# A change to a kernel

A Trainium2 kernel in raw Bass. Each change is traced through the code before it is run; then its result is given, and at the end why.

## The inputs

From the reference program:

~~~python
kernel_name = 'mk_gnn_resnorm_d4_gnn_r8_b9cd20'
~~~

The reference program's inputs, by name, type and shape:

~~~text
x: float32 [6250, 96]
src: int32 [106250]
dst: int32 [106250]
edge_attr_4: float32 [106250, 4]
edge_weight: float32 [106250]
L0_gnn_W1: float32 [96, 96]
L0_gnn_b1: float32 [96]
L0_gnn_W2: float32 [96, 96]
L0_gnn_b2: float32 [96]
L1_gnn_Wl1: float32 [96, 96]
L1_gnn_bl1: float32 [96]
L1_gnn_Wr1: float32 [96, 96]
L1_gnn_Wl2: float32 [96, 96]
L1_gnn_bl2: float32 [96]
L1_gnn_Wr2: float32 [96, 96]
L2_gnn_mlp_w: float32 [96, 192]
L2_gnn_mlp_b: float32 [96]
L3_gnn_W_node: float32 [96, 96]
L3_gnn_b_node: float32 [96]
L3_gnn_g_node: float32 [96]
L3_gnn_beta_node: float32 [96]
L3_gnn_W_edge: float32 [4, 96]
L3_gnn_b_edge: float32 [96]
L3_gnn_g_edge: float32 [96]
L3_gnn_beta_edge: float32 [96]
L3_gnn_W_msg: float32 [288, 96]
L3_gnn_b_msg: float32 [96]
L3_gnn_g_msg: float32 [96]
L3_gnn_beta_msg: float32 [96]
~~~

## The kernel

This version passes the check below. Parts that the changes do not touch are left out, as marked.

~~~python
import concourse.bass as bass
from concourse import mybir
from contextlib import ExitStack
def build(nc, x, pairs, weight_rows, edges, tails, mats_dram, rows_dram, bias_rows, cols, w_edge, out, N, E, F, FE):
    mats = list(mats_dram)
    fp32, bf16, fp16, i32 = mybir.dt.float32, mybir.dt.bfloat16, mybir.dt.float16, mybir.dt.int32
    ALU, ACT, AX = mybir.AluOpType, mybir.ActivationFunctionType, mybir.AxisListType
    P, U = 128, 8
    GE = P * U
    NG = -(-E // GE)
    NG += -NG % 4
    NT = NG * U
# ... lines 13 to 47 left out
    with ctx:
# ... lines 49 to 81 left out
        identb = sb("identb", [P, P], bf16)
# ... lines 83 to 109 left out
        msq = sb("msq", [F, 1])
# ... lines 111 to 191 left out
        R = [tail[:, t_at:t_at + F], R1]
# ... lines 193 to 199 left out
        ps67 = pb("ps67", [P, 8, P])
        ps6 = ps67[:, 0:4, :].rearrange("p b n -> p (b n)")
        ps7 = ps67[:, 4:8, :].rearrange("p b n -> p (b n)")
# ... lines 203 to 269 left out
        with nc.Block() as block:
            @block.vector
            def _(eng):
# ... lines 273 to 300 left out
                link(nc.vector.tensor_copy(identb[:, :], ident[:, :]))
# ... lines 302 to 313 left out
                link(nc.vector.tensor_copy(spread_in[0:NG, 0, :], tmin[0:NG, :].to_broadcast([NG, P])))
                link(nc.vector.tensor_copy(spread_in[0:NG, 1, :], tmax[0:NG, :].to_broadcast([NG, P])))
# ... lines 316 to 328 left out
                link(nc.vector.tensor_tensor(by_group, by_group, gathB.unsqueeze(2).to_broadcast([P, NGATH, U]), ALU.subtract))
# ... lines 330 to 332 left out
                link(nc.vector.tensor_tensor(dstrel[:, :, :], dstrel[:, :, :], grpB.unsqueeze(2).to_broadcast([P, NG, U]), ALU.subtract))
# ... lines 334 to 351 left out
                def to_bound(h):
                    return bound[0:NVT, h * HV:(h + 1) * HV].unsqueeze(2).to_broadcast([NVT, HV, P])
# ... lines 354 to 443 left out
            def _(eng):
                eng.dma_start(first_i, edges["dst"][0:1, :].to_broadcast([P, FT])).then_inc(s_first, 16)
# ... lines 446 to 525 left out
        def one_hot(eng, dest, g, offsets):
            return nc.vector.tensor_tensor(dest, offsets[:, :].unsqueeze(1).to_broadcast([P, U, P]),
                                           dstrel[:, bass.ds(g, 1), :].rearrange("p a u -> p (a u)").unsqueeze(2).to_broadcast([P, U, P]),
# ... lines 529 to 591 left out
        l_ps = [ps6[0:F + 1, P:2 * P], ps7[0:F + 1, P:2 * P]]
# ... lines 593 to 597 left out
        place_ps = [ps6[0:F + 1, 0:P], ps7[0:F + 1, 0:P]]
        turn_ps = ps67
        s1, v1 = [small[:, 16 + 8 * i:16 + 8 * i + CB] for i in range(2)], [small[:, 32 + 8 * i:32 + 8 * i + CB] for i in range(2)]
        def bc(ap):
            return ap.unsqueeze(2).to_broadcast([P, CB, F])
# ... lines 603 to 612 left out
        with nc.Block() as block:
# ... lines 614 to 833 left out
            def _(eng):
                S = strays(eng)
                eng.sem_inc(l_acc, 1)
                def keys(t):
                    if t % 4 == 0:
                        if t >= 12:
                            eng.wait_ge(built, t - 8)
                        nc.vector.tensor_tensor(srchot[(t // 4) % 3], iota_key[:, 0:P].unsqueeze(1).to_broadcast([P, 4, P]),
                                                slo_w[:, t:t + 4].unsqueeze(2).to_broadcast([P, 4, P]), ALU.is_equal)
# ... lines 843 to 845 left out
                def window_hots(piece):
                    a, b = (0, HALF) if piece == 0 else (HALF, NV * NVT)
                    nc.vector.tensor_tensor(hot[:, a * WN:b * WN].rearrange("p (v d) -> p v d", d=WN),
                                            iota0[:, 0:WN].unsqueeze(1).to_broadcast([P, b - a, WN]),
                                            relT[:, a:b].unsqueeze(2).to_broadcast([P, b - a, WN]), ALU.is_equal).then_inc(hot_up, 1)
                def gather_hots(r, k):
# ... lines 852 to 854 left out
                    nc.vector.tensor_tensor(gathot[kk % 2][:, :, :], iota_key[:, 0:P].unsqueeze(1).to_broadcast([P, U, P]),
                                            grel[:, k, :].unsqueeze(2).to_broadcast([P, U, P]), ALU.is_equal).then_inc(gathot_up, 1)
# ... lines 857 to 872 left out
                def stray_sums(r, n_next):
# ... lines 874 to 879 left out
                    with eng.Fori(0, S) as i:
# ... lines 881 to 884 left out
                        nc.vector.tensor_tensor(l_oh, iotak[:, :].unsqueeze(1).to_broadcast([P, U, P]),
                                                l_rel.unsqueeze(2).to_broadcast([P, U, P]), ALU.is_equal).then_inc(l_hot, 1)
# ... lines 887 to 963 left out
                def node_sums(r, c):
# ... lines 965 to 967 left out
                    add = bias_all[:, r - 1, :].unsqueeze(1).to_broadcast([P, CB, F])
# ... lines 969 to 1181 left out
        summed, acc_done, added = sem("summed"), sem("acc_done"), sem("added")
# ... lines 1183 to 1198 left out
        sum_ps = ps6[0:F, 0:P]
        ea_ps2 = ps7[0:KE, 0:P].bitcast(bf16).rearrange("p (h e) -> p h e", h=2)
# ... lines 1201 to 1234 left out
        with nc.Block() as block:
# ... lines 1236 to 1308 left out
            def _(eng):
# ... lines 1310 to 1324 left out
                link(nc.vector.tensor_copy(wwin, ps6[:, 0:NVW * NVT]))
# ... lines 1326 to 1339 left out
                def node_sums(c):
# ... lines 1341 to 1343 left out
                    link(nc.vector.tensor_tensor(RB[:, cb, :], ps23[:, 0:CB, 0:F], bias_bc[:, :].unsqueeze(1).to_broadcast([P, CB, F]), ALU.add))
# ... lines 1345 to 1368 left out
                def into_nodes(k, dense):
                    at = eng.value_load(group_base[0:1, WFIRST + k:WFIRST + k + 1], min_val=0, max_val=NP)
                    eng.wait_ge(summed, k + 1)
                    if k:
                        eng.wait_ge(acc_done, k)
                    if dense:
                        eng.wait_ge(added, dense)
                    nc.vector.tensor_tensor(aggT[:, bass.ds(at, WIN)], aggT[:, bass.ds(at, WIN)], sum_ps[:, 0:WIN], ALU.add).then_inc(acc_done, 1)
                def add_dense(m, groups):
                    eng.wait_ge(wapplied, m + 1)
                    if groups:
                        eng.wait_ge(acc_done, groups)
# ... lines 1381 to 1432 left out
            def _(eng):
# ... lines 1434 to 1436 left out
                for v in range(NVW):
                    last = nc.tensor.transpose(ps6[:, v * NVT:(v + 1) * NVT], wruns[0:NVT, v * P:(v + 1) * P], ident[0:NVT, 0:NVT])
# ... lines 1439 to 1478 left out
                def edge_rows(e):
# ... lines 1480 to 1483 left out
                    nc.tensor.transpose(ea_ps2[:, 0, :], ea_ring[e // EPC % 2][:, e % EPC, 0:KE], identb[:, :])
                    nc.tensor.transpose(ea_ps2[:, 1, :], ea_ring[e // EPC % 2][:, e % EPC, KE:2 * KE], identb[:, :]).then_inc(eaT_ps, 1)
# ... lines 1486 to 1492 left out
                def sums(k):
                    eng.wait_ge(gathot_up, HOT0 + k + 1)
                    if k:
                        eng.wait_ge(acc_done, k)
# ... lines 1497 to 1522 left out
                eng.wait_ge(acc_done, NWG)
# ... lines 1524 to 1583 left out
        with nc.Block() as block:
            @block.scalar
            def _(eng):
# ... lines 1587 to 1598 left out
                def node_features(c):
                    eng.wait_ge(p_mm, c + 3)
                    eng.sem_inc(loop_gate, 1)
                    nc.scalar.activation(rT[:, bass.ds(c * CW, 4 * P)], ps6[0:F, :], ACT.Relu, bias=cvec("b_node"))
                    nc.scalar.activation(rT[:, bass.ds(c * CW + 4 * P, CW - 4 * P)], ps7[0:F, 0:CW - 4 * P], ACT.Relu,
# ... lines 1604 to 1622 left out
            def _(eng):
                eng.sem_inc(p_T, 2)
                eng.sem_inc(p_mm, 2)
                edge_constants("tensor", eng)
                def transposes(c, r):
                    eng.wait_ge(p_in, c + 1)
                    eng.wait_ge(p_xT, c + 1)
                    for j in range(CB):
                        last = nc.tensor.transpose(ps01[0:F, j, :], nodes[r][:, j, :], ident[:, :])
                    last.then_inc(p_T, 1)
                def products(c, r):
                    eng.wait_ge(p_xT, c + 2)
                    eng.wait_ge(p_q, c + 1)
                    for j in range(CB):
                        last = nc.tensor.matmul(ps45[:, j, 0:F], nodesT[r][0:F, j * P:(j + 1) * P], mat("Wdst"), start=True, stop=True)
                    last.then_inc(p_qmm, 1)
                    eng.wait_ge(p_p, c + 1)
                    for j in range(CB):
                        last = nc.tensor.matmul(ps23[:, j, 0:F], nodesT[r][0:F, j * P:(j + 1) * P], mat("Wsrc"), start=True, stop=True)
                    last.then_inc(p_pmm, 1)
                    eng.wait_ge(p_r, c + 1)
                    nc.tensor.matmul(ps6[0:F, :], mat("Wnode"), nodesT[r][0:F, 0:4 * P], start=True, stop=True)
                    nc.tensor.matmul(ps7[0:F, 0:CW - 4 * P], mat("Wnode"), nodesT[r][0:F, 4 * P:CW], start=True, stop=True).then_inc(p_mm, 1)
                eng.wait_ge(bn_link, EDGE_LINKS)
                nc.tensor.matmul(ps45[:, 0, 0:F], ones_row[0:1, :], crow[0:1, :], start=True, stop=True).then_inc(p_crow, 1)
                eng.sem_inc(p_xT, 1)
                eng.sem_inc(p_r, 1)
                transposes(0, 0)
                with eng.Fori(0, NCH // 2) as i:
                    for d in range(2):
                        c, r = i * 2 + (1 + d), (1 + d) % 2
                        transposes(c, r)
                        products(c - 1, 1 - r)
                products(NCH - 1, 0)
            @block.vector
            def _(eng):
                edge_constants("vector", eng)
                nc.vector.memset(qpad, 0.0).then_inc(p_pad, 1)
                nc.vector.memset(spare[F:F + 2, :], 1.0).then_inc(p_pad, 1)
                eng.wait_ge(p_crow, 1)
                nc.vector.tensor_copy(bias_bc[:, :], ps45[:, 0, 0:F]).then_inc(p_q, 1)
                eng.wait_ge(p_q, 1)
                def chunk(c, r, stores):
                    hi, mid, lo = (qparts[r][:, :, part, :] for part in range(3))
                    link = Chain(eng, p_link, c * 4, 4)
                    eng.wait_ge(p_qmm, c + 1)
                    link(nc.vector.tensor_tensor(qf, ps45[:, 0:CB, 0:F], bias_bc[:, :].unsqueeze(1).to_broadcast([P, CB, F]), ALU.add))
                    eng.sem_inc(p_q, 1)
                    eng.wait_ge(m_q[r], stores * 16 + 16)
                    link(nc.vector.tensor_copy(hi, qf))
                    link(nc.vector.tensor_tensor(qf, qf, hi, ALU.subtract))
                    link(nc.vector.tensor_copy(mid, qf))
                    link.done()
                    nc.vector.tensor_tensor(lo, qf, mid, ALU.subtract).then_inc(p_split, 1)
                    eng.wait_ge(p_split, c + 1)
                chunk(0, 0, 0)
                with eng.Fori(0, NCH // 2) as i:
                    chunk(i * 2 + 1, 1, i)
                    chunk(i * 2 + 2, 0, i + 1)
            @block.sync
            def _(eng):
                eng.wait_ge(p_pad, 2)
                for r in range(2):
                    eng.dma_start(qtable[NP + r * (P // 2):NP + (r + 1) * (P // 2), :], qpad[r * (P // 2):(r + 1) * (P // 2), :]).then_inc(m_q[r], 16)
                def store(c, r):
                    eng.wait_ge(p_split, c + 1)
                    eng.dma_start(qtable[bass.ds(c * CW, CW), :].rearrange("(b p) f -> p b f", p=P), qst3[r]).then_inc(m_q[r], 16)
                    eng.wait_ge(p_p, c + 2)
                    eng.dma_start(table[bass.ds(c * CW, CW), :].rearrange("(b p) f -> p b f", p=P),
                                  TAB[:, bass.ds(c * CB, CB), :]).then_inc(p_tab, 16)
                store(0, 0)
                with eng.Fori(0, NCH // 2) as i:
                    store(i * 2 + 1, 1)
                    store(i * 2 + 2, 0)
                eng.wait_ge(p_tab, 16 * NCH)
                eng.wait_ge(m_q[0], 16 * (NCH // 2 + 1) + 16)
                eng.wait_ge(m_q[1], 16 * (NCH // 2) + 16)
        v_link = sem("v_link")
        assert NWG % NROW == 0
        MSG0 = NG + 24
# ... lines 1703 to 1708 stand in the diff
        h32, hsum = [tabf[:, r * UF:(r + 1) * UF] for r in range(2)], big3[:, 0:UF]
        sqbuf = [work[1 + r][:, 0:UF].rearrange("p (u f) -> p u f", f=F) for r in range(2)]
        UW = U * WIN
        oh32 = [o.rearrange("p (u n) -> p u n", n=WIN) for o in (
            flat(oh[0])[:, 0:UW], flat(oh[1])[:, 0:UW], *(tabf[:, 2 * UF + i * UW:2 * UF + (i + 1) * UW] for i in range(2)))]
        ohb = [tabf[:, 2 * UF + 2 * UW:2 * UF + 3 * UW].bitcast(bf16)[:, r * UW:(r + 1) * UW].rearrange("p (u n) -> p u n", n=WIN) for r in range(2)]
        ohT_sb = big2[0:WIN, :].bitcast(bf16)[:, 0:GE].rearrange("p (u e) -> p u e", e=P)
        ohT_ps = ps45[0:WIN, 0:4, :].rearrange("p b n -> p (b n)").bitcast(bf16).rearrange("p (u e) -> p u e", e=P)
        ea_ps = ps45[0:KE, 4, :].bitcast(bf16).rearrange("p (h e) -> p h e", h=2)
        with nc.Block() as block:
            @block.gpsimd
            def _(eng):
                K = passes(eng)
                with eng.Fori(0, K) as k:
                    for g in range(NG):
                        eng.wait_ge(q["hs"], k * NG + max(g - 1, 2))
                        eng.sem_inc(loop_gate, 1)
                        for u in range(U):
                            eng.indirect_dma_start(
                                out=rows[g % NROW][:, u, :], out_offset=None, in_=table[:, :],
                                in_offset=bass.IndirectOffsetOnAxis(ap=idx_all[:, g, u:u + 1], axis=0)).then_inc(gathered[g % NROW], 16)
            @block.sync
            def _(eng):
                K = passes(eng)
                eng.dma_start(spare[F:F + 1, 0:NP], degrow.rearrange("(a b) p -> a (b p)", a=1)).then_inc(f_deg, 16)
                eng.wait_ge(f_deg, 16)
                with eng.Fori(0, K) as k:
                    eng.wait_ge(q_pass, k + 1)
                    eng.sem_inc(loop_gate, 1)
                    for g in range(NG):
                        at = eng.value_load(basek_i[0:1, g:g + 1], min_val=0, max_val=NP)
                        eng.wait_ge(q["pre"], k * NG + g + 1)
                        eng.dma_start(qwin[g % 2][0:WIN, :], qtable[bass.ds(at, WIN), :]).then_inc(q_win[g % 2], 16)
            @block.scalar
            def _(eng):
                K = passes(eng)
                for c in range(NCH):
                    w = min(CW, N - c * CW)
                    nc.scalar.activation(work[1][0:F, 0:w], rT[:, c * CW:c * CW + w], ACT.Square, accum_out=bn[:, 16 + c:17 + c]).then_inc(f_stat, 1)
                    eng.wait_ge(f_stat, c + 1)
                batch_stddev(eng, 8, 1)
                eng.sem_inc(loop_gate, 1)
                with eng.Fori(0, K) as k:
                    def wait(name, g):
                        eng.wait_ge(q[name], k * NG + g + 3)
                    def operands(g, r):
                        wait("eaT", g)
                        nc.scalar.activation(eaT[r][:, :, :], ea_ps, ACT.Copy).then_inc(q["eaTs"], 1)
                    def features(g, r):
                        wait("er", g)
                        wait("pre", g - 1)
                        nc.scalar.activation(big[0:F, :], flat(ps01[0:F, :, :]), ACT.Relu, bias=cvec("b_edge")).then_inc(q["ers"], 1)
                    def messages(g, r):
                        wait("hs", g)
                        eng.wait_ge(summed, k * NG + MSG0 + g + 3)
                        nc.scalar.activation(h32[r], hsum, ACT.Relu).then_inc(q["relu"], 1)
                        wait("relu", g)
                        nc.scalar.activation(flat(sqbuf[r]), h32[r], ACT.Square).then_inc(q["sq"], 1)
                    def narrow_hots(g, s):
                        wait("oh", g)
                        wait("ohT", g - 2)
                        nc.scalar.activation(flat(ohb[s % 2]), flat(oh32[s]), ACT.Copy).then_inc(q["ohb"], 1)
                    for g in range(2):
                        narrow_hots(g, g)
                        operands(g, g)
                        features(g, g)
                    for g in range(NG):
                        messages(g, g % 2)
                        if g + 2 < NG:
                            narrow_hots(g + 2, (g + 2) % 4)
                            operands(g + 2, g % 2)
                            features(g + 2, g % 2)
            @block.vector
            def _(eng):
                K = passes(eng)
                for name in names:
                    eng.sem_inc(q[name], 2)
                eng.sem_inc(acc_done, MSG0 - NWG + 2)
                link = Chain(eng, k_link, 11, 4)
                start_phase(link, aggT)
                link(nc.vector.memset(msq[:, :], 0.0))
# ... lines 1790 to 1796 left out
                with eng.Fori(0, K) as k:
# ... lines 1798 to 1805 left out
                    def wait(name, g):
                        eng.wait_ge(q[name], k * NG + g + 3)
                    def hots(g, s, free=False):
                        if not free:
                            eng.wait_ge(summed, k * NG + MSG0 + (g + 1))
# ... lines 1811 to 1814 left out
                    def transposed(g, r):
                        wait("ohT", g)
                        wait("pre", g - 1)
                        nc.vector.tensor_copy(flat(ohT_sb), flat(ohT_ps)).then_inc(q["ohTs"], 1)
                    def add_rows(g):
                        wait("pre", g)
                        wait("relu", g - 1)
                        eng.wait_ge(gathered[g % NROW], k * (NG // NROW * 16 * U) + NWG // NROW * (16 * U) + (g // NROW + 1) * (16 * U))
                        nc.vector.tensor_tensor(hsum.rearrange("p (u f) -> p u f", f=F), ps23[:, :, 0:F], rows[g % NROW][:, :, :], ALU.add).then_inc(q["hs"], 1)
                    def accumulate_sums(g, r):
                        add = accumulate(eng, aggT, g, (ps6, ps7)[r][0:F, 0:WIN])
                        eng.wait_ge(summed, k * NG + MSG0 + g + 5)
                        eng.wait_ge(acc_done, k * NG + MSG0 + g + 2)
                        add().then_inc(acc_done, 1)
                        wait("msq", g - 1)
                        nc.vector.tensor_tensor(msq[:, :], msq[:, :], (ps6, ps7)[r][0:F, P:P + 1], ALU.add).then_inc(q["msq"], 1)
                    def step(g):
                        r = g % 2
                        add_rows(g)
                        if g + 2 < NG:
                            hots(g + 2, (g + 2) % 4, free=g < 2)
                        if g:
                            accumulate_sums(g - 1, 1 - r)
                        if g + 2 < NG:
                            transposed(g + 2, r)
                    hots(0, 0, free=True)
                    hots(1, 1, free=True)
                    transposed(0, 0)
                    transposed(1, 1)
                    for g in range(NG):
                        step(g)
                    accumulate_sums(NG - 1, 1)
                    eng.wait_ge(acc_done, k * NG + MSG0 + (NG + 2))
                    wait("msq", NG - 1)
                    end_pass(link)
                    link.done()
            @block.tensor
            def _(eng):
                K = passes(eng)
                eng.sem_inc(summed, MSG0 - NWG + 4)
                eng.wait_ge(s_rest, 16)
                with eng.Fori(0, K) as k:
                    def wait(name, g):
                        eng.wait_ge(q[name], k * NG + g + 3)
                    def operands(g, s):
                        r = s % 2
                        wait("eaTs", g - 1)
                        nc.tensor.transpose(ea_ps[:, 0, :], ea6[:, g, 0:KE], identb[:, :])
                        nc.tensor.transpose(ea_ps[:, 1, :], ea6[:, g, KE:2 * KE], identb[:, :]).then_inc(q["eaT"], 1)
                        wait("ohb", g)
                        wait("ohTs", g - 1)
                        for u in range(U):
                            last = nc.tensor.transpose(ohT_ps[:, u, :], ohb[r][:, u, :], identb[:, :])
                        last.then_inc(q["ohT"], 1)
                        wait("eaTs", g)
                        wait("ers", g - 1)
                        for u in range(U):
                            last = nc.tensor.matmul(ps01[0:F, u, :], w6[:, u % UH, :], eaT[r][:, u // UH, :], start=True, stop=True)
                        last.then_inc(q["er"], 1)
                    def preact(g, r, half):
                        wait("ers", g)
                        wait("ohTs", g)
                        wait("hs", g - 1)
                        eng.wait_ge(q_win[r], (k * (NG // 2) + half) * 16 + 16)
                        for u in range(U):
                            nc.tensor.matmul(ps23[:, u, 0:F], big[0:F, u * P:(u + 1) * P], mat("Wfeat"), start=True, stop=False)
                            for part in range(3):
                                last = nc.tensor.matmul(ps23[:, u, 0:F], ohT_sb[:, u, :], qwin[r][0:WIN, part * F:(part + 1) * F],
                                                        start=False, stop=part == 2)
                        last.then_inc(q["pre"], 1)
                    def sums(g, s):
                        r = s % 2
                        wait("relu", g)
                        wait("sq", g)
                        wait("msq", g - 2)
                        eng.wait_ge(acc_done, k * NG + MSG0 + g + 1)
                        ps = (ps6, ps7)[r]
                        for u in range(U):
                            nc.tensor.matmul(ps[0:F, 0:WIN], h32[r][:, u * F:(u + 1) * F], oh32[s][:, u, :], start=(u == 0), stop=(u == U - 1))
                        for u in range(U):
# ... lines 1895 to 1906 stand in the diff
                    for g in range(NG):
                        step(g)
        f_link, f_in, f_T, f_out, f_dma, f_free, f_d = sem("f_link"), sem("f_in"), sem("f_T"), sem("f_out"), sem("f_dma"), sem("f_free"), sem("f_d")
        f_read, f_ext = sem("f_read"), sem("f_ext")
        root0, FIRST, LAST = roots[0], 1 + LN_FIRST, LN_SECOND
        PER = FIRST + LAST
        ot = [big[:, 0:CB * F].rearrange("p (b f) -> p b f", f=F), big2[:, 0:CB * F].rearrange("p (b f) -> p b f", f=F)]
        tabw = TAB[:, :, :].rearrange("p b f -> p (b f)")
        part = [[tabw[0:F + 2 * n, (2 * r + n) * CW:(2 * r + n + 1) * CW] for n in range(2)] for r in range(2)]
        ttf = [work[1][:, 0:CB * F].rearrange("p (b f) -> p b f", f=F), work[2][:, 0:CB * F].rearrange("p (b f) -> p b f", f=F)]
        sums_scale, nodes_scale = work[3][0:F, 0:F], work[3][0:F + 2, F:2 * F]
        scale_cols = work[3][0:F, 2 * F:3 * F + 2]
        with nc.Block() as block:
            @block.scalar
            def _(eng):
                batch_stddev(eng, 0, 2)
                def load(c, r):
                    eng.wait_ge(f_T, c + 1)
                    eng.sem_inc(loop_gate, 1)
                    nc.scalar.activation(part[r][0], aggT[:, bass.ds(c * CW, CW)], ACT.Copy)
                    nc.scalar.activation(part[r][1], spare[0:F + 2, bass.ds(c * CW, CW)], ACT.Copy).then_inc(f_in, 1)
                load(0, 0)
                with eng.Fori(0, NCH // 2) as i:
                    for d in range(2):
                        c, r = i * 2 + (1 + d), (1 + d) % 2
                        load(c, r)
                        stddev(eng, ttf[1 - r], s1r[1 - r], v1r[1 - r], c + (root0 - 1))
                stddev(eng, ttf[0], s1r[0], v1r[0], NCH - 1 + root0)
            @block.vector
            def _(eng):
                eng.sem_inc(f_out, 2)
                link = Chain(eng, bn_link, EDGE_LINKS + BN_LINKS + 2, BN_LINKS + 6)
                link(nc.vector.tensor_reduce(bcol(14), aggT[:, 0:N], AX.X, ALU.add))
                batchnorm(eng, link, bcol(14), msq[:, :], E, "g_msg", "beta_msg", 0, 2)
                link(nc.vector.tensor_scalar(scale_cols[:, 0:F], ident[0:F, 0:F], bcol(8), None, ALU.mult))
                link(nc.vector.tensor_copy(scale_cols[:, F:F + 1], bcol(1)))
                link(nc.vector.tensor_copy(scale_cols[:, F + 1:F + 2], bcol(9)))
                eng.sem_inc(f_d, 1)
                link(nc.vector.tensor_scalar(sums_scale, ident[0:F, 0:F], bcol(0), None, ALU.mult))
                eng.wait_ge(f_ext, 1)
                link(nc.vector.tensor_copy(nodes_scale, ps6[0:F + 2, 0:F]))
                link.done()
                eng.sem_inc(f_d, 1)
                eng.sem_inc(f_read, 2)
                def first(c, r, base):
                    link = Chain(eng, f_link, base, FIRST)
                    eng.wait_ge(f_T, c + 3)
                    eng.wait_ge(f_out, c + 1)
                    link(nc.vector.tensor_tensor(ttf[r], psA[r][:, 0:CB, 0:F], X[:, bass.ds(c * CB, CB), :], ALU.add))
                    eng.sem_inc(f_read, 1)
                    ln_first(link, ttf[r], s1r[r])
                    eng.sem_inc(nd_var, 1)
                    link.done()
                def second(c, r, base):
                    link = Chain(eng, f_link, base, LAST)
                    eng.wait_ge(f_free, c + 1)
                    ln_second(eng, link, lambda j: ot[r][:, j, :], ttf[r], s1r[r], v1r[r], c + root0).then_inc(f_out, 1)
                    link.done()
                first(0, 0, 0)
                with eng.Fori(0, NCH // 2) as i:
                    for d in range(2):
                        c, r = i * 2 + (1 + d), (1 + d) % 2
                        first(c, r, c * PER - LAST)
                        second(c - 1, 1 - r, c * PER + (FIRST - LAST))
                second(NCH - 1, 0, (NCH - 1) * PER + FIRST)
            @block.tensor
            def _(eng):
                eng.sem_inc(f_T, 2)
                eng.wait_ge(f_d, 1)
                nc.tensor.transpose(ps6[0:F + 2, 0:F], scale_cols, ident[0:F, 0:F]).then_inc(f_ext, 1)
                eng.wait_ge(f_d, 2)
                def product(c, r):
                    eng.wait_ge(f_in, c + 1)
                    eng.wait_ge(f_read, c + 1)
                    for j in range(CB):
                        a, b = (x[:, j * P:(j + 1) * P] for x in part[r])
                        nc.tensor.matmul(psA[r][:, j, 0:F], a, sums_scale, start=True, stop=False)
                        last = nc.tensor.matmul(psA[r][:, j, 0:F], b, nodes_scale, start=False, stop=True)
                    last.then_inc(f_T, 1)
                product(0, 0)
# ... lines 1987 to 2032 left out
    P = 128
# ... lines 2034 to 2047 left out
~~~

## The check

Each version is built for the chip and then run in the instruction-level simulator with its race detector on. The run must end, and the outputs must be finite and agree with the reference within bounds. A version can fail by a data race, a semaphore race, a deadlock, NaN or inf, wrong values, a read of memory that it has not written, or a refusal by the build. The simulator fills memory that was never written with NaN and refuses most reads of bytes that still belong to an earlier tile.

## Change 1, to the kernel above

~~~diff
--- before.py
+++ after.py
@@ -1703,6 +1703,7 @@
         names = "oh ohb eaT eaTs ohT ohTs er ers pre hs relu sq msq".split()
         q = {name: sem(f"q_{name}") for name in names}
         q_win = [sem("q_win0"), sem("q_win1")]
+        BUSY = 10
         q_pass, f_stat, f_deg = sem("q_pass"), sem("f_stat"), sem("f_deg")
         tabf = TAB[:, :, :].rearrange("p b f -> p (b f)")
         UF = U * F
@@ -1895,12 +1896,18 @@
                             last = nc.tensor.matmul(ps[0:F, P:P + 1], sqbuf[r][:, u, :], w_all[:, g, u:u + 1],
                                                     start=(u == 0), stop=(u == U - 1))
                         last.then_inc(summed, 1)
+                    def keep_busy(g):
+                        eng.wait_ge(acc_done, k * NG + MSG0 + g + 1)
+                        for i in range(BUSY):
+                            nc.tensor.matmul((ps6, ps7)[g % 2], identb[:, :], identb[:, :].unsqueeze(1).to_broadcast([P, 4, P]), start=True, stop=True)
                     def step(g):
                         if g + 1 < NG:
                             preact(g + 1, (g + 1) % 2, (g + 1) // 2)
                         if g + 2 < NG:
                             operands(g + 2, (g + 2) % 4)
                         sums(g, g % 4)
+                        if g + 1 < NG:
+                            keep_busy(g + 1)
                     operands(0, 0)
                     preact(0, 0, 0)
                     operands(1, 1)
~~~

### Trace

1. Hunks, in order.
   - Hunk 1 adds the Python constant `BUSY = 10`. It makes no semaphore and no tile.
   - Hunk 2 adds `keep_busy(g)` on the tensor queue: one wait on `acc_done`, then ten matmuls `identb` x broadcast `identb` into all of `(ps6, ps7)[g % 2]`, with no increment.
   - It also adds the call `keep_busy(g + 1)` after `sums(g, g % 4)` in `step(g)`, under `if g + 1 < NG`.

2. Operands. `ps6 = ps67[:, 0:4, :]` flattened is 4*128 = 512 columns. If `pb` gives fp32, that is one 2 KiB bank, the limit for one matmul. The stationary operand is [128,128] bf16. The moving one is [128,4,128] with step 0 on the middle dim, which is 512 elements. `identb` is written by `link(nc.vector.tensor_copy(identb[:, :], ident[:, :]))` in an earlier block, and the passing `operands` already reads it in this block. Whether the builder accepts a 3-D moving operand beside a 2-D output is not visible in the printed lines; the counts agree and nothing shown forbids it.

3. Does the filler damage a live accumulation group? `keep_busy(g+1)` follows `sums(g)` on the queue and writes the other bank. The groups of `sums(g+1)` come later into the filler's bank, each with `start=(u == 0)`, so they overwrite. Matmuls complete in program order, so no sum of g+1 is lost. What matters is whether the earlier occupant of that bank, g-1, has been read out entirely.

4. Readers of the bank. Per group j, `accumulate_sums(j, r)` on vector does two reads:
   - `add().then_inc(acc_done, 1)`, which reads `[0:F, 0:WIN]`;
   - then `wait("msq", j - 1)` and `tensor_tensor(msq, msq, (ps6, ps7)[r][0:F, P:P + 1]).then_inc(q["msq"], 1)`, which reads column 128.
   
   The `acc_done` increment belongs to the first read alone. The second read follows it on the queue.

5. Values. On entry `acc_done` is NWG, and `eng.sem_inc(acc_done, MSG0 - NWG + 2)` makes it MSG0+2. After the add of group j in pass k it is k*NG + MSG0 + j + 3. The wait in `keep_busy(g)` is k*NG + MSG0 + g + 1, so it needs j = g-2. `q["msq"]` starts at 2 and reaches k*NG + j + 3 after group j. In `sums(g)`, `wait("msq", g - 2)` asks k*NG + g + 1, again j = g-2. So `sums` guards both reads, while `keep_busy` guards only the first.

6. First trips, k = 0.
   - `step(0)` calls `keep_busy(1)`: it needs MSG0+2, already met by the initial increment, and bank ps7 has no reader in this pass yet. This trip closes, as far as readers in this phase go.
   - `step(1)` calls `keep_busy(2)`: it needs MSG0+3, met by the add of group 0 from ps6. The ten matmuls then write all 512 columns of ps6, including column 128. Vector still has to read `ps6[0:F, P:P+1]` for group 0.

7. Does another wait cover the msq read of group 0 before `keep_busy(2)`? The tensor waits in front of it:
   - `preact(2)`: `ers` 2, `ohTs` 2, `hs` 1, `q_win`. `ohTs` 2 comes from `transposed(2, 0)` in vector `step(0)`; `hs` 1 from `add_rows(1)` in vector `step(1)`. Both precede `accumulate_sums(0)`.
   - `operands(3)`: `eaTs` 2 and 3, `ohb` 3, `ohTs` 2, `ers` 2. `oh` 3 comes from `hots(3)`, also before `accumulate_sums(0)`.
   - `sums(1)`: `relu` 1, `sq` 1, `wait("msq", -1)` = 2 (initial), and `acc_done` MSG0+2.
   
   `transposed(3)` comes after the msq read, but tensor first waits for `ohTs` 3 in `preact(3)`, which is later. Nothing covers it.

8. Middle trip, `keep_busy(g)` inside `step(g-1)`: `sums(g-1)` gives msq only up to g-3, and `hs` g-1 precedes `accumulate_sums(g-2)`. The same gap is there. The last call, `keep_busy(NG-1)`, has msq of NG-3 unguarded. `keep_busy(0)` is never called.

9. Does vector's queue order save it? The increment fires when the add completes, and the msq instruction still has to read. Tensor is released at that same moment. A TensorE write and a VectorE read in one bank and quadrant is the `PSUM_COLLISION` case of the Trainium skill's PSUM page, and here even the address overlaps. A late read would also take an identity product (0 or 1) into `msq`.

10. Deadlock check: the new wait equals the `acc_done` wait of the coming `sums(g)`. Vector's add of g-2 needs only `summed` of g-2, already issued, so it is reachable.

11. Weighing: shape and deadlock worries give nothing firm. Wrong `msq` values depend on the schedule, but the unordered write and read of column 128 exist on every pass from `keep_busy(2)` on. The forecast is a data race between the filler matmuls and the vector `msq` read in ps6/ps7.

Verdict before the run: it fails with a data race (chance of passing: 4 in 100).

### Result

The version failed with a data race.

~~~text
PsumBankConflict: PSUM bank conflict (core 0): PE WRITE(ps67) and the earlier DVE READ(ps67) both use PSUM bank 6, partitions 0-31, and nothing orders them: the earlier instruction is DVE instruction #4063 and engine PE is only synchronized with DVE instructions through #4062.
Prior Instruction I-42111 : DVE TensorTensor wait:S[q_msq]>=R[DVE_tmp_42048] out=[dt.float32@msq_set:[[1, 96], [1, 1]]] in=[dt.float32@msq_set:[[1, 96], [1, 1]], dt.float32@ps67_set+128:[[1024, 96], [1, 1]]] op=AluOpType.add  update:S[q_msq]++1
Current Instruction I-46353 :  PE Matmult wait:S[acc_done]>=R[PE_tmp_46350] out=[dt.float32@ps67_set:[[1024, 128], [1, 512]]] in=[dt.bfloat16@identb_set:[[128, 128], [0, 4], [1, 128]], dt.bfloat16@identb_set:[[128, 128], [1, 128]]] start_tensor_calc=True stop_tensor_calc=True tile_size=(128, 128) tile_position=(0, 0) 
~~~

## Trying a fix

Steps 5 to 9 found this. The PE write to `ps67` is the `keep_busy` filler; DVE #4063 is the `msq` read at column 128, while the `acc_done` wait reaches only #4062. The repair must supply the `msq` wait that `sums` already has.

~~~diff
--- before.py
+++ after.py
@@ -1898,4 +1898,5 @@
                         last.then_inc(summed, 1)
                     def keep_busy(g):
+                        wait("msq", g - 2)
                         eng.wait_ge(acc_done, k * NG + MSG0 + g + 1)
                         for i in range(BUSY):
~~~

The wait asks for k * NG + g + 1, which the `msq` read of group g-2 supplies, or at g = 1 the initial 2 or the previous pass's last group. Vector reaches that read with only `summed` of g-2 and `pre` of g-1, both issued before the filler, so no cycle appears. Left open are the builder's view of the 3-D moving operand and left-out lines such as `end_pass`; the run already reached the filler, so the risk is small. Chance of passing: 92 in 100.

The patched version passed the check.

The pass confirms that one added wait closes the conflict in the simulator; the patched version was not run on a chip. It cures the fault and gives up only an overlap: the filler can no longer start between the add and the `msq` read. The forecast's "only `summed` of g-2 and `pre` of g-1" is false: `add_rows(g-1)` also waits on `relu` and `gathered`, and `accumulate_sums` on `acc_done`.

## Why change 1 failed

The deciding rule, borne out by the message and the code, is that a wait covers the vector queue only up to the instruction whose increment it needs. Before the change, the `msq` wait in `sums` stood ahead of every write to these banks in the pass loop; the filler wrote before it. On a chip, by the Trainium skill's PSUM page, such an overlap raises an error and can corrupt the read.

The trace in hindsight. The forecast was right. Step 5 decided it, by finding the second read that `sums` guards and `keep_busy` does not; steps 6 and 7 then show that no earlier wait covers it.

Step 10 is false in "Vector's add of g-2 needs only `summed` of g-2": `accumulate_sums` also waits on `acc_done` at k*NG + MSG0 + j + 2, and `add_rows(g-1)` ahead of it waits on `pre`, `relu` and `gathered`. Its conclusion holds, as the patched version keeps that wait and passed.

Step 7 takes the `oh` increment from `hots`, whose body is left out. The operands printed in the message settle step 2's doubts: fp32 output, and the 3-D moving operand was accepted.

To carry over. When filler matmuls are put before a guarded PSUM write, check that the waits ahead of them on the tensor queue cover every earlier reader of the bank in the quadrants they write, not only of the columns that the guarded write uses. A semaphore raised by the first of two reads on the vector queue does not cover the second.
